# A change to a kernel

A Trainium2 kernel in raw Bass. Each change is traced through the code before it is run; then its result is given, and at the end why.

## The inputs

From the reference program:

~~~python
kernel_name = 'mk_flamingo_gated_d1_seqx_r4_4389c5'
~~~

The reference program's inputs, by name, type and shape:

~~~text
x: float32 [8, 256, 256]
ctx_1024: float32 [8, 256, 256]
mask_BxS2_bf1: bool [8, 256]
mask_BxSxS2_bf1: bool [8, 256, 256]
g_xattn: float32 [1]
g_ffn: float32 [1]
L0_xattn_Wq: float32 [256, 256]
L0_xattn_Wk: float32 [256, 256]
L0_xattn_Wv: float32 [256, 256]
L0_xattn_Wo: float32 [256, 256]
L0_xattn_bo: float32 [256]
L0_ffn_clip_x: float32 [1]
L0_ffn_clip_down: float32 [1]
L0_ffn_w_gate: float32 [704, 256]
L0_ffn_w_up: float32 [704, 256]
L0_ffn_w_down: float32 [256, 704]
~~~

## The kernel

This version passes the check below. Parts that the changes do not touch are left out, as marked.

~~~python
from contextlib import ExitStack
import concourse.bass as bass
from concourse import mybir
P = 128
ALU = mybir.AluOpType
ACT = mybir.ActivationFunctionType
AX = mybir.AxisListType
F32 = mybir.dt.float32
BF16 = mybir.dt.bfloat16
U8 = mybir.dt.uint8
MAGIC = 12582912.0
QMAX = 127.0
MASKED = 1e30
EPS = 1e-5
class Chain:
    def __init__(self, engine, sem):
        self.engine, self.sem, self.base, self.n = engine, sem, 0, 0
    def then(self, instruction):
        instruction.then_inc(self.sem, 1)
        self.n += 1
        return self.base + self.n
    def wait(self):
        self.engine.wait_ge(self.sem, self.base + self.n)
    def step(self, instruction):
        self.then(instruction)
        self.wait()
    def loop(self, i, per_iteration):
        self.before = self.base + self.n
        self.per = per_iteration
        self.base, self.n = self.before + i * per_iteration, 0
    def end(self, iterations):
        assert self.n == self.per, (self.n, self.per)
        self.base, self.n = self.before + iterations * self.per, 0
def flamingo_block(nc, x, ctx_in, mask_rows, mask_full, g_xattn, g_ffn, Wq, Wk, Wv, Wo, bo,
                   clip_x, clip_down, w_gate, w_up, w_down, out):
    B, S, E = x.shape
    I = w_gate.shape[0]
    H = 16
    D = E // H
    EC = E // P
    QC = S // P
    NT = B * QC
    T = B * S
    IC = -(-I // P)
    ILAST = I - (IC - 1) * P
    GROUPS = H // 4
    TERM_GROUPS = ((0, 3, 0), (3, 2, 1), (5, 1, 2))
    HI, MID, LO = (0, 2), (1, 1), (2, 0)
    KR = 6 * D
    KM = KR + 2
    HH = H // 2
    NCH = 4
    CW = T // NCH
    CT = CW // P
    PE_AT = {("pv", 3): H + 1, "max_tr": 1, ("back", 3): H + 3, ("pv", 0): 5, "att_tr": H + 5, "out": H + 7,
             ("pv", 1): 9, "next_max_tr": 9, ("back", 0): 11, ("pv", 2): 13, ("back", 1): 13, ("back", 2): H}
    DVE_AT = {("rec", 0): 12, ("div", 0): 13, ("rec", 1): 14, ("div", 1): 14, ("rec", 2): H, ("div", 2): H + 1,
              ("div", 3): H + 5, ("rec", 3): H + 4, "residual": H + 8, ("stats", 0): H + 10, ("stats", 1): H + 11,
              "means": H + 12}
    ACT_AT = {("ot", 3): H + 1, "max": 1, ("ot", 0): 7, "att": H + 5, ("ot", 1): 11, "next_max": 9, ("ot", 2): 13}
    POOL_CHUNKS, DVE_CHUNKS = (1, 4), (0, 2, 3, 5)
    SCALE = float(D) ** -0.5
    assert E == 2 * P and S == 2 * P and D == 16 and CW == 512
    scratch = nc.dram_tensor("qk_parts", (B, 2, 3, E, S), BF16).ap()
    x_dram = x.rearrange("b (c p) e -> p (b c) e", p=P)
    ctx_dram = ctx_in.rearrange("b (c p) e -> p (b c) e", p=P)
    out_dram = out.rearrange("b (c p) e -> p (b c) e", p=P)
    with ExitStack() as stack:
        def sb(name, shape, dt=F32):
            return stack.enter_context(nc.sbuf_tensor(name, shape, dt))
        def pb(name, shape, dt=F32):
            return stack.enter_context(nc.psum_tensor(name, shape, dt))
        def sem(name):
            return stack.enter_context(nc.semaphore(name))
# ... lines 75 to 118 left out
        w_scale_x = sb("w_scale_x", [P, 2 * IC])
        h_max = sb("h_max", [P, NCH * IC])
        big = sb("big", [P, IC * T])
        words = 2 * H * S // 2
# ... lines 123 to 127 left out
        arena = sb("arena", [P, 8192])
        used = [0]
        def part(size, first=False):
            used[0] = size if first else used[0] + size
            assert used[0] <= 8192
            return arena[:, used[0] - size:used[0]]
# ... lines 134 to 191 left out
        poison_sum, x_over_scale, last_hat = sem("poison_sum"), sem("x_over_scale"), sem("last_hat")
        xq_ready, xq_tr, xq_t_ready = sem("xq_ready"), sem("xq_tr"), sem("xq_t_ready")
        pool_h_done, up_copied, pool_x = sem("pool_h_done"), sem("up_copied"), sem("pool_x")
# ... lines 195 to 199 left out
        dve_chain, pool_chain = sem("dve_chain"), sem("pool_chain")
        G, CLIP, TG, EXPC, SIG = (scal[:, n:n + 2] for n in (0, 2, 4, 6, 8))
        AMAX, S_X, INV_X, HMAX, S_H, INV_H, OUT_S, PSUM_, PALL, TMP, TMP2 = (scal[:, n:n + 1] for n in range(10, 21))
        block = stack.enter_context(nc.Block())
        def tiles(b):
            return slice(QC * b, QC * b + QC) if isinstance(b, int) else bass.ds(b * QC, QC)
        def tile(t):
            return slice(t, t + 1) if isinstance(t, int) else bass.ds(t, 1)
        def at_head(places, h, b, p, first=False, ahead=True):
            return [(what, b - 1, 1 - p) if at >= H else (what, b, p) for what, at in places.items()
                    if at == h + H and not first or at == h and (ahead or "next" not in what)]
        def leftover(places):
            return [what for what, at in sorted(places.items(), key=lambda x: x[1]) if at >= H]
        def w_load(queue, n, w):
            queue.dma_start(w_rows[:, n], w.rearrange("(c p) e -> p c e", p=P)).then_inc(w_in[n], 16)
        def ctx_load(queue, b):
            if b >= 2:
                queue.wait_ge(ct_done, b - 1)
            queue.dma_start(ctx_rows[:, b % 2], ctx_dram[:, tiles(b)]).then_inc(c_in[b % 2], 16)
        def product_free(n, c):
            if c in POOL_CHUNKS:
                return pool_h_done, 2 * n + (c // 3 + 1)
            return h_done, 4 * n + (DVE_CHUNKS.index(c) + 1)
        def hats(n):
            return v_all[:, n * CT:(n + 1) * CT].rearrange("p t e -> p (t e)")
        def alone(engine):
            engine.sem_inc(carrier, 1)
        def pairs(engine, first, last, step):
            with engine.Fori(0, (last - first + 1) // 2) as i:
                step(i * 2 + first, first % 2, i)
                step(i * 2 + (first + 1), 1 - first % 2, i)
        @block.sync
        def _(sp):
            def x_load(b):
                if b >= 2:
                    sp.wait_ge(x_in[b % 2], 16 * (b // 2))
                sp.dma_start(x_rows[:, tiles(b)], x_dram[:, tiles(b)]).then_inc(x_in[b % 2], 16)
# ... lines 237 to 259 left out
            def stack_load(b, p, half):
                h = slice(HH * half, HH * half + HH)
                parts_of = [scratch[tile(b), w].rearrange("a k (d h) s -> (a k d) h s", h=H) for w in range(2)]
                done = stack_in[p][half]
                for at, n, k in TERM_GROUPS:
                    sp.dma_start(q_st[at * D:(at + n) * D, p, h], parts_of[0][0:n * D, h]).then_inc(done, 16)
                    sp.dma_start(k_st[at * D:(at + n) * D, p, h], parts_of[1][k * D:(k + n) * D, h]
                                 ).then_inc(done, 16)
            def max_rows(b, p, half):
                sp.wait_ge(mp_done, 2 * b + half + 1)
                for k in range(2):
                    sp.dma_start(q_st[KR + k:KR + k + 1, p, HH * half:HH * half + HH],
                                 max_parts[:, half, k]).then_inc(max_in[half], 16)
# ... lines 273 to 286 left out
            for p in range(2):
                sp.wait_ge(parts_out[p], 16 + 16 * B // 2)
            def step(b, p, i=None, ahead=True, after=True):
                max_rows(b, p, 1)
                if after:
                    sp.wait_ge(s_done, H * b + HH)
                    stack_load(b + 2, p, 0)
                if ahead:
                    max_rows(b + 1, 1 - p, 0)
                if after:
                    sp.wait_ge(s_done, H * b + H)
                    stack_load(b + 2, p, 1)
# ... lines 299 to 312 left out
        def _(pool):
# ... lines 314 to 324 left out
            def rstd(y, var, v, t, out):
                alone(pool)
                chain.step(pool.tensor_scalar(v, var, EPS, None, ALU.add))
                chain.step(pool.tensor_tensor(y, v, minus_half[:], ALU.pow))
                chain.step(pool.tensor_tensor(t, v, y, ALU.mult))
                chain.step(pool.tensor_tensor(v, t, y, ALU.mult))
                alone(pool)
                chain.step(pool.tensor_scalar(t, v, -0.5, 1.5, ALU.mult, ALU.add))
                alone(pool)
                return pool.tensor_tensor(out, y, t, ALU.mult)
            def project_rstd(b, p, i=None):
                pool.wait_ge(stats_done, b + 1)
                rstd(rs1[:, p], mv1[:, p, :, 1], newton[:, 0], newton[:, 1], rs1[:, p]).then_inc(rstd_done, 1)
            def lo_parts(b, p):
                for w in range(2):
                    pool.wait_ge(mid_done, 2 * b + w + 1)
                    pool.tensor_tensor(parts[:, p, w, LO[w]], resid[:, p, w], parts[:, p, w, MID[w]],
                                       ALU.subtract).then_inc(lo_done, 1)
            def project(b, p, i=None):
                project_rstd(b + 3, 1 - p)
                lo_parts(b, p)
# ... lines 346 to 350 left out
            pool.wait_ge(ones_rows, 1)
            with pool.Fori(0, 2) as i:
                chain.loop(i, 10)
                project(i * 2, 0)
                project(i * 2 + 1, 1)
            chain.end(2)
            def v_copy(b, p):
                alone(pool)
                pool.tensor_copy(v_cur[:, p, :, :, 0:D],
                                 v_all[:, tiles(b)].rearrange("p c (h d) -> p c h d", h=H)).then_inc(v_ready, 1)
            def max_split(b, half):
                pool.wait_ge(mf_done, 2 * b + half + 1)
                alone(pool)
                chain.step(pool.tensor_copy(max_parts[:, half, 0], max_f[:, half]))
                pool.tensor_tensor(max_parts[:, half, 1], max_f[:, half], max_parts[:, half, 0],
                                   ALU.subtract).then_inc(mp_done, 1)
            def second_rstd(b):
                pool.wait_ge(means_done, b + 1)
                alone(pool)
                rstd(newton[:, 2], mv2_now[:, :, 1], newton[:, 0], newton[:, 1], rs2[:, tiles(b)]).then_inc(rs2_ready, 1)
            def hat(b):
                pool.wait_ge(v_ready, b + 1)
                pool.wait_ge(rs2_ready, b + 2)
                for c in range(QC):
                    t = tile(b * QC + c)
                    done = pool.tensor_scalar(v_all[:, t].squeeze(1), x_rows[:, t].squeeze(1), mv2_now[:, c, 0:1],
                                              rs2[:, t], ALU.subtract, ALU.mult)
                done.then_inc(hat_done, 1)
            def step(b, p, i=None, first=False, early=False, ahead=True):
                if not first:
                    pool.wait_ge(max_in[1], 32 * b)
                max_split(b, 1)
# ... lines 383 to 385 left out
                if ahead:
                    if not first:
                        pool.wait_ge(pv_done, GROUPS * b)
                    v_copy(b + 1, 1 - p)
                if not early:
                    hat(b - 2)
                if ahead:
                    pool.wait_ge(max_in[0], 32 * (b + 1))
                    max_split(b + 1, 0)
                if not first:
                    second_rstd(b - 1)
            project(4, 0)
# ... lines 398 to 416 left out
            def over_scale(n):
                pool.tensor_scalar(xq[:, n % 2].rearrange("p t e -> p (t e)"), hats(n), INV_X, MAGIC, ALU.mult, ALU.add
                                   ).then_inc(pool_x, 1)
# ... lines 420 to 422 left out
            over_scale(2)
            for n in range(NCH):
                for m, c in enumerate(POOL_CHUNKS):
                    pool.wait_ge(silu_done, n * IC + c + 4)
                    pool.wait_ge(up_copied, 2 * n + m + 1)
                    pool.tensor_tensor(h_all[:, c, n * CW:(n + 1) * CW], up_scaled[:], silu[:, 1], ALU.mult
                                       ).then_inc(pool_h_done, 1)
                    if n == 0 and m == 0:
                        pool.wait_ge(xq_ready, 2)
                        over_scale(3)
# ... lines 433 to 437 left out
        def _(act):
# ... lines 439 to 443 left out
            def weight_copy(n):
                act.wait_ge(w_tr, n + 1)
                src = spare[n % 2][:].rearrange("p (c f) -> p c f", c=EC)
                if n < 2:
                    for c in range(EC):
                        done = act.activation(w_t[:, n, c].rearrange("p (d h) -> p d h", d=D),
                                              src[:, c].rearrange("p (h d) -> p d h", d=D), ACT.Copy)
                else:
                    done = act.activation(w_t[:, n], src, ACT.Copy)
                done.then_inc(w_ready, 1)
            def xt_copy(b, p):
                act.wait_ge(xt_done, b + 1)
                act.activation(xn_t[:, p], bank_b[:, p], ACT.Copy).then_inc(xn_t_ready, 1)
# ... lines 457 to 480 left out
            def max_copy(b, half, start=False):
                act.wait_ge(mt_done, 2 * b + half + 1)
                if not start:
                    act.wait_ge(mp_done, 2 * b + half - 1)
                act.activation(max_f[:, half], bank_m[0:HH, 0:S], ACT.Copy).then_inc(mf_done, 1)
# ... lines 486 to 488 left out
            def round_weights(first, last):
                if last > first:
                    act.wait_ge(w_scaled, 1)
                for rows, n, r in weight_pieces[first:last]:
                    act.activation(rows, rows, ACT.Identity, scale=w_inv[0:r, n:n + 1], bias=magic[0:r]
                                   ).then_inc(w_rounded, 1)
            def mask_biases(b):
                act.wait_ge(mask_in, 16)
                t = bass.ds(b * (2 * QC), 2 * QC)
                act.activation(mask_bias[:, t], mask_u8[:, t], ACT.Identity, scale=MASKED, bias=minus_masked[:]
                               ).then_inc(mask_ready, 1)
            def project_and_mask(b, p, j):
                project(b, p, j)
                mask_biases(b)
# ... lines 503 to 513 left out
            def exp(b, h, start):
                act.wait_ge(s_done, H * b + h + 1)
                if not (start and h < HH):
                    act.wait_ge(pv_done, GROUPS * b + h // 4 - 1)
                act.activation(p_buf[:, h % HH], bank_a[:, h % 2].rearrange("p (c s) -> p c s", c=QC), ACT.Exp,
                               scale=SCALE).then_inc(exp_done, 1)
            def ot_copy(b, g, start=False):
                act.wait_ge(pv_done, GROUPS * b + g + 1)
                if not start:
                    act.wait_ge(ot_tr, GROUPS * b + g - 1)
                act.activation(o_t[:, g % 2], bank_o[:, 0:S], ACT.Copy).then_inc(ot_done, 1)
            def att_copy(b):
                act.wait_ge(at_tr, b + 1)
                act.activation(att_t[:], bank_m[:].rearrange("p (c s) -> p c s", c=EC), ACT.Copy
                               ).then_inc(at_done, 1)
            def ffn_weights(n):
                act.wait_ge(wq_tr, n + 1)
                bank = bank_b[:, n % 2].bitcast(BF16)
                if n < 6:
                    g, c = n // 3, 2 * (n % 3)
                    w = min(2 * P, I - c * P)
                    act.activation(wgu_t[:, g, :, c * P:c * P + w],
                                   bank[:, 0:2 * EC * P].rearrange("p (k f) -> p k f", k=EC)[:, :, 0:w],
                                   ACT.Copy).then_inc(wq_ready, 1)
                elif n < 9:
                    c = 2 * (n - 6)
                    w = 2 if n < 8 else 1
# ... lines 541 to 544 left out
            def other(what, b, start=False):
                if what == "max":
                    max_copy(b, 1, start)
                elif what == "next_max":
                    max_copy(b + 1, 0)
                elif what == "att":
                    att_copy(b)
                else:
                    ot_copy(b, what[1], start and what[1] < 2)
            def step(b, p, i=None, first=False, ahead=True):
                for h in range(H):
                    exp(b, h, first)
                    for what, of, _ in at_head(ACT_AT, h, b, p, first, ahead):
                        other(what, of, first)
                    if not ahead and h >= HH:
                        ffn_weights(h - HH)
            step(0, 0, first=True)
# ... lines 562 to 576 left out
            def xq_copy(n):
                act.wait_ge(xq_tr, n + 1)
                act.activation(xq_t[:, :, bass.ds(n * CW, CW)],
                               bank_m[:].bitcast(BF16).rearrange("p (k t) -> p k t", k=EC), ACT.Copy
                               ).then_inc(xq_t_ready, 1)
            def silus(n, copy=True):
                for c in range(IC):
# ... lines 584 to 589 left out
                    if c in POOL_CHUNKS:
                        act.wait_ge(up_done, u + 1)
                        act.activation(up_scaled[:], bank_a[:, 0], ACT.Copy, scale=w_scale_x[:, IC + c:IC + c + 1]
                                       ).then_inc(up_copied, 1)
                    if c == 3 and copy:
                        xq_copy(n + 1)
            act.activation(xq[:, 1].rearrange("p t e -> p (t e)"), hats(1), ACT.Identity, scale=INV_X, bias=magic[:]
                           ).then_inc(x_over_scale, 1)
            xq_copy(0)
            with act.Fori(0, NCH - 1) as n:
                silus(n)
            silus(3, copy=False)
            act.wait_ge(h_scale_ready, 1)
            with act.Fori(0, NCH) as n:
                for q in range(CT):
                    t = n * CT + q
# ... lines 606 to 609 left out
        def _(dve):
# ... lines 611 to 617 left out
            def stats(b, p, j):
                dve.wait_ge(x_in[p], j * 16 + 16)
                alone(dve)
                for c in range(QC):
                    chain.then(dve.bn_stats(stats1[:, p, c], x_rows[:, tile(b * QC + c)]))
                chain.wait()
                alone(dve)
                for c in range(QC):
                    done = dve.bn_aggr(mv1[:, p, c], stats1[:, p, c])
                done.then_inc(stats_done, 1)
            def normalise(b, p):
                dve.wait_ge(rstd_done, b + 1)
                for c in range(QC):
                    done = dve.tensor_scalar(xn[:, p, c], x_rows[:, tile(b * QC + c)].squeeze(1),
                                             mv1[:, p, c, 0:1], rs1[:, p, c:c + 1], ALU.subtract, ALU.mult)
                done.then_inc(xn_ready, 1)
            def ctx_copy(b, p):
                dve.wait_ge(ct_done, b + 1)
                dve.tensor_copy(ctx_t[:, p], bank_b[:, 2 + p]).then_inc(ctx_t_ready, 1)
            def maxima(b, p, h, bank):
                dve.wait_ge(a_done, H * b + h + 1)
                dve.tensor_reduce(neg_max[:, p, :, h], bank.rearrange("p (c s) -> p c s", c=QC),
                                  axis=AX.X, op=ALU.max, negate=True).then_inc(max_done, 1)
            def project(b, p, j, xs=True, st=True, heads=None):
                if xs:
                    normalise(b + 2, p)
                if st:
                    stats(b + 3, 1 - p, j + 1 + p)
                for w in range(2):
                    dve.wait_ge(hi_done, 2 * b + w + 1)
                    dve.tensor_tensor(resid[:, p, w], bank_a[:, w], parts[:, p, w, HI[w]], ALU.subtract
                                      ).then_inc(res_done, 1)
                    if heads:
                        maxima(0, 0, heads[w], bank_m[:])
                if heads:
                    maxima(0, 0, heads[2], bank_m[:])
                if xs:
                    ctx_copy(b + 2, p)
                if heads:
                    maxima(0, 0, heads[3], bank_m[:])
            def mask_sums(n):
                dve.wait_ge(mask_in, 16)
                t = bass.ds(n * (NT // 4), NT // 4)
                chain.then(dve.tensor_reduce(mask_sum[:, t], mask_u8[:, t], axis=AX.X, op=ALU.add))
            def weight_amax(g):
                dve.wait_ge(ffn_w_in, 80)
                chain.then(dve.tensor_reduce(w_amax[:, bass.ds(g * IC, IC - 1)], wgu_rows[:, tile(g), 0:IC - 1].squeeze(1),
                                             axis=AX.X, op=ALU.max, apply_absolute_value=True))
                chain.then(dve.tensor_reduce(w_amax[0:ILAST, bass.ds(g * IC + (IC - 1), 1)],
                                             wgu_rows[0:ILAST, tile(g), IC - 1].squeeze(1),
                                             axis=AX.X, op=ALU.max, apply_absolute_value=True))
            chain.step(dve.memset(w_amax[:], 1.0))
            chain.then(dve.memset(h_max[:], 0.0))
            stats(0, 0, 0)
            normalise(0, 0)
            stats(1, 1, 0)
            normalise(1, 1)
            ctx_copy(0, 0)
            stats(2, 0, 1)
            ctx_copy(1, 1)
            with dve.Fori(0, 2) as i:
                chain.loop(i, 8)
                project(i * 2, 0, i)
                mask_sums(i * 2)
                project(i * 2 + 1, 1, i)
                mask_sums(i * 2 + 1)
                weight_amax(i)
            chain.end(2)
            dve.wait_ge(pad_in, 16)
            dve.tensor_copy(pad_f[:], pad_u8[:]).then_inc(pad_ready, 1)
            chain.wait()
            dve.tensor_reduce(mask_all[:], mask_sum[:], axis=AX.X, op=ALU.min).then_inc(all_ready, 1)
            project(4, 0, 2, heads=range(0, 4))
            chain.step(dve.tensor_reduce(w_amax[:, 2 * IC:], wd_rows[:], axis=AX.X, op=ALU.max, apply_absolute_value=True))
            chain.step(dve.tensor_scalar(w_scale[:], w_amax[:], 1.0 / QMAX, None, ALU.mult))
            dve.reciprocal(w_inv[:], w_scale[:]).then_inc(w_scaled, 1)
            project(5, 1, 2, st=False, heads=range(4, 8))
            dve.wait_ge(tanhs, 2)
            dve.tensor_scalar(tg_bo[:], tg_bo[:], TG[:, 0:1], None, ALU.mult).then_inc(tg_ready, 1)
            chain.step(dve.tensor_scalar(EXPC, EXPC, 1.0, None, ALU.add))
            chain.then(dve.reciprocal(SIG, EXPC))
            dve.wait_ge(full_counted, 1)
            chain.step(dve.tensor_tensor(poison[:], mask_sum[:], bank_o[:, 0:NT], ALU.min))
            chain.step(dve.reciprocal(poison[:], poison[:]))
            chain.step(dve.tensor_scalar(poison[:], poison[:], 0.0, None, ALU.mult))
            dve.tensor_reduce(PSUM_, poison[:], axis=AX.X, op=ALU.add).then_inc(poison_sum, 1)
            dve.tensor_scalar(gate_x[:], poison[:], TG[:, 0:1], None, ALU.add).then_inc(gate_ready, 1)
            dve.tensor_copy(full_rows[:], bank_o[:, NT:NT + 1]).then_inc(full_ready, 1)
            project(6, 0, 3, xs=False, st=False, heads=range(8, 12))
            project(7, 1, 3, xs=False, st=False, heads=range(12, 16))
            rows = bank_m[:, 0:QC * P].rearrange("p (c h x) -> p c h x", c=QC, h=4)
            def reciprocals(b, g):
                dve.wait_ge(ot_tr, GROUPS * b + g + 1)
                chain.then(dve.reciprocal(rec[:, g % 2], rows[:, :, :, D]))
            def divide(b, p, g):
                chain.wait()
                dve.tensor_tensor(att[:, p, :, 4 * D * g:4 * D * (g + 1)].rearrange("p c (h d) -> p c h d", h=4),
                                  rows[:, :, :, 0:D],
                                  rec[:, g % 2].unsqueeze(3).to_broadcast([P, QC, 4, D]), ALU.mult
                                  ).then_inc(nrm_done, 1)
            def residual(b):
                dve.wait_ge(x_res_ready, b + 1)
                dve.wait_ge(wo_done, b + 1)
                for c in range(QC):
                    t = tile(b * QC + c)
                    done = dve.scalar_tensor_tensor(x_rows[:, t].squeeze(1), bank_m[:, c * E:(c + 1) * E],
                                                    gate_x[:, t], x_rows[:, t].squeeze(1), ALU.mult, ALU.add)
                done.then_inc(x2_done, 1)
            def row_stats(b, c):
                dve.wait_ge(x2_done, b + 1)
                alone(dve)
                chain.then(dve.bn_stats(stats2[:, c], x_rows[:, tile(b * QC + c)]))
            def row_means(b):
                chain.wait()
                if isinstance(b, int):
                    dve.wait_ge(rs2_ready, b + 1)
                    if b:
                        dve.wait_ge(hat_done, b)
                else:
                    dve.wait_ge(hat_done, b)
                alone(dve)
                for c in range(QC):
                    done = dve.bn_aggr(mv2_now[:, c], stats2[:, c])
                done.then_inc(means_done, 1)
            def row_maxima(b):
                dve.wait_ge(hat_done, b + 1)
                dve.tensor_reduce(row_max[:, tiles(b)], v_all[:, tiles(b)], axis=AX.X, op=ALU.max,
                                  apply_absolute_value=True).then_inc(row_done, 1)
            def last_row_maxima():
                dve.wait_ge(means_done, B)
                dve.wait_ge(v_ready, B)
                for c in range(QC):
                    chain.then(dve.tensor_scalar(v_all[:, (B - 1) * QC + c], x_rows[:, (B - 1) * QC + c], mv2_now[:, c, 0:1], None,
                                                 ALU.subtract))
                chain.wait()
                dve.tensor_reduce(row_max[:, tiles(B - 1)], v_all[:, tiles(B - 1)], axis=AX.X, op=ALU.max, apply_absolute_value=True
                                  ).then_inc(row_done, 1)
            def whole_weights(u):
                ranges = ((wgu_b[:, :, 0:IC - 1], wgu_rows[:, :, 0:IC - 1]),
                          (wgu_b[0:ILAST, :, IC - 1], wgu_rows[0:ILAST, :, IC - 1]), (wd_b[:], wd_rows[:]))
                if u == 0:
                    dve.wait_ge(w_rounded, 2 * IC + EC)
                    for whole, rounded in ranges:
                        chain.then(dve.tensor_scalar(whole, rounded, -MAGIC, None, ALU.add))
                if u == 2:
                    chain.wait()
                    for whole, _ in ranges:
                        done = dve.tensor_scalar(whole, whole, QMAX, -QMAX - 1, ALU.min, ALU.max)
                    done.then_inc(w_whole, 1)
                if u == 3:
                    for c in range(EC):
                        done = dve.tensor_scalar(wd_diag[:, c], ident_f[:], w_scale[:, 2 * IC + c:2 * IC + c + 1],
                                                 None, ALU.mult)
                    done.then_inc(diag_ready, 1)
            def other(what, b, p):
                if what == "residual":
                    residual(b)
                elif what == "means":
                    row_means(b)
                elif what[0] == "stats":
                    row_stats(b, what[1])
                elif what[0] == "rec":
                    reciprocals(b, what[1])
                else:
                    divide(b, p, what[1])
            def step(b, p, first=False, early=False, ahead=True):
                for h in range(H):
                    for what, of, q in at_head(DVE_AT, h, b, p, first):
                        other(what, of, q)
                    if h == H - 2 and not early:
                        row_maxima(b - 2)
                    if ahead:
                        maxima(b + 1, 1 - p, h, bank_b[:, h % 4])
                    elif h % 2:
                        whole_weights(h // 2)
            step(0, 0, first=True, early=True)
            step(1, 1, early=True)
            with dve.Fori(0, 2) as i:
                chain.loop(i, 12)
                step(i * 2 + 2, 0)
                step(i * 2 + 3, 1)
            chain.end(2)
            step(6, 0)
            step(7, 1, ahead=False)
            for what in leftover(DVE_AT):
                if what == "residual":
                    row_maxima(B - 2)
                other(what, 7, 1)
            last_row_maxima()
            dve.wait_ge(diag_done, 1)
            chain.step(dve.tensor_reduce(PALL, bank_o[:, E:E + P], axis=AX.X, op=ALU.add))
            chain.then(dve.tensor_tensor(SIG[:, 0:1], SIG[:, 0:1], PALL, ALU.add))
            dve.tensor_copy(wd_scale[:], bank_o[:, 0:E]).then_inc(wd_scale_ready, 1)
            dve.wait_ge(rs2_ready, B + 1)
            dve.wait_ge(row_done, B)
            last = slice((B - 1) * QC, B * QC)
            chain.step(dve.tensor_tensor(row_max[:, last], row_max[:, last], rs2[:, last], ALU.mult))
            dve.tensor_reduce(TMP, row_max[:], axis=AX.X, op=ALU.max).then_inc(amax_part, 1)
            dve.wait_ge(amax_spread, 1)
            chain.step(dve.tensor_reduce(AMAX, bank_m[:, 0:P], axis=AX.X, op=ALU.max))
            chain.step(dve.tensor_scalar(S_X, AMAX, SIG[:, 0:1], 1.0 / QMAX, ALU.mult, ALU.mult))
            dve.reciprocal(INV_X, S_X).then_inc(scale_ready, 1)
            dve.wait_ge(scale_ready, 1)
            def quantise(n, a):
                dve.wait_ge(xq_tr, n)
                if isinstance(n, int):
                    dve.wait_ge(x_over_scale, 1)
                else:
                    dve.wait_ge(pool_x, n - 1)
                chain.then(dve.tensor_scalar(xq_b[:], xq[:, tile(a)].squeeze(1), -MAGIC, QMAX, ALU.add, ALU.min))
            def clip():
                chain.wait()
                dve.tensor_scalar(xq_b[:], xq_b[:], -QMAX - 1, None, ALU.max).then_inc(xq_ready, 1)
            chain.step(dve.tensor_scalar(xq[:, 0].rearrange("p t e -> p (t e)"), hats(0), INV_X, MAGIC, ALU.mult, ALU.add))
            chain.then(dve.tensor_scalar(xq_b[:], xq[:, 0], -MAGIC, QMAX, ALU.add, ALU.min))
            chain.then(dve.tensor_scalar(w_scale_x[:], w_scale[:, 0:2 * IC], S_X, None, ALU.mult))
            clip()
            quantise(1, 1)
            clip()
            up_banks = (bank_b[:, 3], bank_a[:, 0], bank_a[:, 1])
            dve.wait_ge(pad_zero, 2)
            MAX_PAIRS = ((0, 2), (1, 3), (4, 5))
            def h_maxima(n, pair):
                c, d = MAX_PAIRS[pair]
                for m in (c, d):
                    if m in POOL_CHUNKS:
                        dve.wait_ge(pool_h_done, 2 * n + m // 3 + 2)
                    else:
                        dve.wait_ge(h_done, 4 * n + DVE_CHUNKS.index(m) + 3)
                chain.then(dve.tensor_reduce(h_max[:, bass.ds(n * IC + 2 * pair, 2)],
                                             h_all[:, c:d + 1:d - c, bass.ds(n * CW, CW)], axis=AX.X, op=ALU.max,
                                             apply_absolute_value=True))
            def products(n, ahead=False):
                for c, pair in zip(DVE_CHUNKS, (None, None, 0, 1)):
                    r, u = (P if c < IC - 1 else ILAST), n * IC + c
                    dve.wait_ge(up_done, u + 1)
                    dve.wait_ge(silu_done, u + 4)
                    dve.scalar_tensor_tensor(h_all[0:r, c, bass.ds(n * CW, CW)], up_banks[c % 3][0:r],
                                             w_scale_x[0:r, IC + c:IC + c + 1], silu[0:r, c % 3],
                                             ALU.mult, ALU.mult).then_inc(h_done, 1)
                    if pair is not None:
                        h_maxima(n, pair)
                    if ahead and c == 3:
                        quantise(n + 2, n)
                    if ahead and c == IC - 1:
                        clip()
                h_maxima(n, 2)
            with dve.Fori(0, 2) as n:
                chain.loop(n, IC // 2 + 1)
                products(n, ahead=True)
            chain.end(2)
            products(2)
            products(3)
            chain.wait()
            dve.tensor_reduce(TMP2, h_max[:], axis=AX.X, op=ALU.max).then_inc(amax_part, 1)
            dve.wait_ge(amax_spread, 2)
            chain.step(dve.tensor_reduce(HMAX, bank_m[:, 0:P], axis=AX.X, op=ALU.max))
            chain.step(dve.tensor_scalar(S_H, HMAX, SIG[:, 1:2], 1.0 / QMAX, ALU.mult, ALU.mult))
            dve.reciprocal(INV_H, S_H).then_inc(h_scale_ready, 1)
            chain.step(dve.tensor_scalar(OUT_S, S_H, TG[:, 1:2], None, ALU.mult))
            chain.then(dve.tensor_scalar(wd_scale[:], wd_scale[:], OUT_S, None, ALU.mult))
            def whole(b):
                def round_tile(i):
                    dve.wait_ge(y_rounded, i + 1)
                    dve.tensor_scalar(hq[:, :, i * P:(i + 1) * P], h_round[:, i % CT], -MAGIC, None, ALU.add
                                      ).then_inc(y_free, 1)
                def clip_tile(i):
                    t = slice(i * P, (i + 1) * P)
                    dve.wait_ge(y_free, i + CT + 1)
                    dve.tensor_scalar(hq[:, :, t], hq[:, :, t], QMAX, -QMAX - 1, ALU.min, ALU.max
                                      ).then_inc(hq_ready, 1)
                i = b * QC
                round_tile(i)
                if b == 0:
                    clip_tile(i)
                round_tile(i + 1)
                if b:
                    clip_tile(i)
                clip_tile(i + 1)
            def scale_down(b):
                if b == 0:
                    chain.wait()
                dve.wait_ge(down_done, b + 1)
                dve.tensor_tensor(v_all[:, tiles(b)], bank_b[:, b % 4].rearrange("p (c e) -> p c e", c=QC),
                                  wd_scale[:].unsqueeze(1).to_broadcast([P, QC, E]), ALU.mult
                                  ).then_inc(y_scaled, 1)
            for b in range(B):
                whole(b)
                if b >= 2:
                    scale_down(b - 2)
            scale_down(B - 2)
            scale_down(B - 1)
            dve.wait_ge(y_scaled, B + 4)
            dve.tensor_tensor(x_rows[:, tiles(B - 1)], x_rows[:, tiles(B - 1)], v_all[:, tiles(B - 1)], ALU.add
                              ).then_inc(out_last, 1)
        @block.tensor
        def _(pe):
            mm, tr = nc.tensor.matmul, nc.tensor.transpose
            pe.wait_ge(idents, 4)
            def weight_tr(n):
                pe.wait_ge(w_in[n], 16)
                for k in range(EC):
                    for f in range(EC):
                        done = tr(spare[n % 2][:, k * E + f * P:k * E + (f + 1) * P],
                                  w_rows[:, n, f, k * P:(k + 1) * P], ident_f[:])
                done.then_inc(w_tr, 1)
            def x_tr(b, p, j):
                pe.wait_ge(xn_ready, b + 1)
                for k in range(EC):
                    for c in range(QC):
                        done = tr(bank_b[:, p, k * S + c * P:k * S + (c + 1) * P],
                                  xn[:, p, c, k * P:(k + 1) * P], ident_f[:])
                done.then_inc(xt_done, 1)
                pe.wait_ge(c_in[p], 16 * j + 16)
                for k in range(EC):
                    for c in range(QC):
                        done = tr(bank_b[:, 2 + p, k * S + c * P:k * S + (c + 1) * P],
                                  ctx_rows[:, p, c, k * P:(k + 1) * P], ident_f[:])
                done.then_inc(ct_done, 1)
            def max_tr(b, p, half, used):
                pe.wait_ge(*used)
                pe.wait_ge(max_done, H * b + HH * (half + 1))
                for c in range(QC):
                    done = tr(bank_m[0:HH, c * P:(c + 1) * P], neg_max[:, p, c, HH * half:HH * (half + 1)],
                              ident_f[:])
                done.then_inc(mt_done, 1)
                return mf_done, 2 * b + half + 1
            def early_scores(h):
                if h % HH == 0:
                    pe.wait_ge(stack_in[0][h // HH], 96)
                if h == HH:
                    pe.wait_ge(mf_done, 1)
                if h:
                    pe.wait_ge(max_done, h)
                else:
                    pe.wait_ge(w_ready, 4)
                    pe.wait_ge(mask_ready, B // 2)
                for c in range(QC):
                    to = bank_m[:, c * S:(c + 1) * S]
                    mm(to, q_st[0:KR, 0, h, c * P:(c + 1) * P], k_st[0:KR, 0, h], start=True, stop=False)
                    done = mm(to, ident_b[:], mask_bias[:, c], start=False, stop=True)
                done.then_inc(a_done, 1)
            def project(b, p, j, ahead=True, heads=None):
                for w, (src, ready, done) in enumerate(((xn_t, xn_t_ready, q_done), (ctx_t, ctx_t_ready, k_done))):
                    pe.wait_ge(ready, b + 1)
                    pe.wait_ge(res_done, 2 * b + w + 1)
                    for f in range(EC):
                        for k in range(EC):
                            last = mm(bank_a[:, w, f * S:(f + 1) * S], w_t[:, w, k, f * P:(f + 1) * P],
                                      src[:, p, k * S:(k + 1) * S], start=(k == 0), stop=(k == EC - 1))
                    last.then_inc(done, 1)
                    if heads:
                        early_scores(heads[w])
                pe.wait_ge(v_stored, b + 1)
                if heads and b == 6:
                    pe.wait_ge(gate_ready, 1)
                    pe.wait_ge(full_ready, 1)
                for c in range(QC):
                    for k in range(EC):
                        last = mm(bank_o[:, c * E:(c + 1) * E], ctx_t[:, p, k * S + c * P:k * S + (c + 1) * P],
                                  w_t[:, 2, k], start=(k == 0), stop=(k == EC - 1))
                last.then_inc(v_done, 1)
                if heads:
                    early_scores(heads[2])
                if ahead:
                    x_tr(b + 2, p, j + 1)
                if heads:
                    early_scores(heads[3])
            weight_tr(0)
            weight_tr(1)
            x_tr(0, 0, 0)
            pe.wait_ge(w_ready, 1)
            weight_tr(2)
            x_tr(1, 1, 0)
            pe.wait_ge(w_ready, 3)
            with pe.Fori(0, 2) as i:
                project(i * 2, 0, i)
                project(i * 2 + 1, 1, i)
            weight_tr(3)
            project(4, 0, 2, heads=range(0, 4))
            project(5, 1, 2, heads=range(4, 8))
            pe.wait_ge(pad_ready, 1)
            pe.wait_ge(all_ready, 1)
            pe.wait_ge(v_stored, 7)
            tr(bank_o[:, 0:NT], pad_f[:], ident_f[0:NT, 0:NT])
            mm(bank_o[:, NT:NT + 1], ones_f[:], mask_all[:], start=True, stop=True).then_inc(full_counted, 1)
            used = max_tr(0, 0, 0, (w_ready, 4))
            project(6, 0, 3, ahead=False, heads=range(8, 12))
            project(7, 1, 3, ahead=False, heads=range(12, 16))
            pe.wait_ge(ones_rows, 1)
            def ffn_weights(n):
                if n == 0:
                    pe.wait_ge(w_whole, 1)
                    pe.wait_ge(max_done, B * H)
                bank = bank_b[:, n % 2].bitcast(BF16)
                if n >= 2:
                    pe.wait_ge(wq_ready, n - 1)
                if n < 6:
                    g = n // 3
                    for k in range(EC):
                        for a in range(2):
                            c = 2 * (n % 3) + a
                            r = P if c < IC - 1 else ILAST
                            done = tr(bank[:, (2 * k + a) * P:(2 * k + a) * P + r],
                                      wgu_b[0:r, g, c, k * P:(k + 1) * P], ident_b[0:r, 0:r])
                else:
                    cs = ((0, 1), (2, 3), (4,), (5,))[n - 6]
                    for a, c in enumerate(cs):
                        r = P if c < IC - 1 else ILAST
                        for f in range(EC):
                            done = tr(bank[0:r, a * E + f * P:a * E + (f + 1) * P],
                                      wd_b[:, f, c * P:c * P + r], ident_b[:])
                done.then_inc(wq_tr, 1)
            def attend(masked):
                def scores_for_max(b, p, j, h):
                    if h % HH == 0:
                        pe.wait_ge(stack_in[p][h // HH], 96 * j + 96)
                    pe.wait_ge(max_done, H * b + h - 3)
                    for c in range(QC):
                        to = bank_b[:, h % 4, c * S:(c + 1) * S]
                        done = mm(to, q_st[0:KR, p, h, c * P:(c + 1) * P], k_st[0:KR, p, h], start=True,
                                  stop=not masked)
                        if masked:
                            done = mm(to, ident_b[:], mask_bias[:, tile(b * QC + c)].squeeze(1), start=False, stop=True)
                    done.then_inc(a_done, 1)
                def scores_for_exp(b, p, h, start=False):
                    if h % HH == 0:
                        pe.wait_ge(max_in[h // HH], 32 * b + 32)
                    if not (start and h < 2):
                        pe.wait_ge(exp_done, H * b + h - 1)
                    for k in range(QC):
                        to = bank_a[:, h % 2, k * S:(k + 1) * S]
                        done = mm(to, k_st[0:KM, p, h, k * P:(k + 1) * P], q_st[0:KM, p, h], start=True,
                                  stop=not masked)
                        for c in range(QC if masked else 0):
                            done = mm(to[:, c * P:(c + 1) * P],
                                      mask_bias[:, tile(b * QC + c), k * P:(k + 1) * P].squeeze(1), ident_b[:],
                                      start=False, stop=(c == QC - 1))
                    done.then_inc(s_done, 1)
                def product_with_v(b, p, g, start=False):
                    if g == 0:
                        pe.wait_ge(v_ready, b + 1)
                    pe.wait_ge(exp_done, H * b + 4 * g + 4)
                    if not start:
                        pe.wait_ge(ot_done, GROUPS * b + g)
                    for k in range(QC):
                        for n in range(4):
                            h = 4 * g + n
                            done = mm(bank_o[n * 2 * D:(n + 1) * 2 * D, 0:S], v_cur[:, p, k, h],
                                      p_buf[:, h % HH, k], start=(k == 0), stop=(k == QC - 1))
                    done.then_inc(pv_done, 1)
                def back_tr(b, g, used):
                    pe.wait_ge(*used)
                    pe.wait_ge(ot_done, GROUPS * b + g + 1)
                    for c in range(QC):
                        done = tr(bank_m[:, c * P:(c + 1) * P], o_t[:, g % 2, c * P:(c + 1) * P], ident_f[:])
                    done.then_inc(ot_tr, 1)
                    return nrm_done, GROUPS * b + g + 1
                def att_tr(b, p, used):
                    pe.wait_ge(*used)
                    for f in range(EC):
                        for c in range(QC):
                            done = tr(bank_m[:, f * S + c * P:f * S + (c + 1) * P],
                                      att[:, p, c, f * P:(f + 1) * P], ident_f[:])
                    done.then_inc(at_tr, 1)
                    return at_done, b + 1
                def project_out(b, used):
                    pe.wait_ge(*used)
                    pe.wait_ge(at_done, b + 1)
                    for c in range(QC):
                        for f in range(EC):
                            done = mm(bank_m[:, c * E:(c + 1) * E], att_t[:, f, c * P:(c + 1) * P], w_t[:, 3, f],
                                      start=(f == 0), stop=(f == EC - 1))
                    done.then_inc(wo_done, 1)
                    return x2_done, b + 1
                def other(what, b, p, used, start=False):
# ... lines 1094 to 1101 left out
                    if what[0] == "back":
                        return back_tr(b, what[1], used)
                    product_with_v(b, p, what[1], start and what[1] == 0)
                    return used
                def step(b, p, j, used, first=False, ahead=True):
                    for h in range(H):
                        scores_for_exp(b, p, h, first)
                        if ahead:
                            scores_for_max(b + 1, 1 - p, j + p, h)
                        for what, of, q in at_head(PE_AT, h, b, p, first, ahead):
                            used = other(what, of, q, used, first)
                        if not ahead and h >= H // 2:
                            ffn_weights(h - H // 2)
                    return used
                def last_used(b):
                    at, what = max((at, what) for what, at in PE_AT.items() if what[0] == "back" and at < H)
                    return nrm_done, GROUPS * (b - 1) + what[1] + 1
                pe.wait_ge(res_done, 2 * B + 2)
                pe.wait_ge(v_stored, B + 1)
                used = step(0, 0, 0, (mf_done, 1), first=True)
                with pe.Fori(0, 3) as i:
                    b = i * 2 + 1
                    used = step(b, 1, i, last_used(b))
# ... lines 1125 to 1133 left out
            full = pe.value_load(full_rows[0:1, 0:1], min_val=0, max_val=P * S)
            with pe.If(full == P * S):
                used = attend(False)
            with pe.Else():
                attend(True)
            pe.wait_ge(*used)
            def spread(to, column):
                return tr(to, column.to_broadcast([P, P]), ident_f[:])
# ... lines 1142 to 1149 left out
            def xq_transpose(n):
                pe.wait_ge(xq_ready, n + 1)
                bank = bank_m[:].bitcast(BF16)
                for k in range(EC):
                    for t in range(CT):
                        done = tr(bank[:, k * CW + t * P:k * CW + (t + 1) * P], xq_b[:, t, k * P:(k + 1) * P],
                                  ident_b[:])
                done.then_inc(xq_tr, 1)
            xq_transpose(0)
            up_banks = (bank_b[:, 3], bank_a[:, 0], bank_a[:, 1])
            def gate_up(n, ahead=True):
                pe.wait_ge(xq_t_ready, n + 1)
                for c in range(IC):
                    r, u = (P if c < IC - 1 else ILAST), n * IC + c
                    for g, (to, free, done) in enumerate((
# ... lines 1165 to 1171 left out
                        last.then_inc(done, 1)
                    if ahead and c == 2:
                        xq_transpose(n + 1)
            with pe.Fori(0, NCH - 1) as n:
                gate_up(n)
            gate_up(NCH - 1, ahead=False)
            pe.wait_ge(amax_part, 2)
            spread(bank_m[:, 0:P], TMP2).then_inc(amax_spread, 1)
            def down(n, p, i=None):
                for q in range(2):
                    b = n * 2 + q
                    pe.wait_ge(y_scaled, b + 1)
                    for c in range(QC):
                        pe.wait_ge(hq_ready, b * QC + c + 1)
                        for f in range(IC):
                            last = mm(bank_b[:, 2 * p + q, c * E:(c + 1) * E],
                                      hq[:, f, bass.ds(b * S + c * P, P)], wd_t[:, f],
                                      start=(f == 0), stop=(f == IC - 1))
                    last.then_inc(down_done, 1)
            pe.wait_ge(pad_zero, 2)
            pairs(pe, 0, 3, down)
_INS = ['x', 'ctx_1024', 'mask_BxS2_bf1', 'mask_BxSxS2_bf1', 'g_xattn', 'g_ffn', 'L0_xattn_Wq', 'L0_xattn_Wk',
        'L0_xattn_Wv', 'L0_xattn_Wo', 'L0_xattn_bo', 'L0_ffn_clip_x', 'L0_ffn_clip_down', 'L0_ffn_w_gate',
        'L0_ffn_w_up', 'L0_ffn_w_down']
def kernel(**inputs):
    import numpy as _np
    import concourse.bacc as _bacc
    from concourse import mybir as _mybir
    from concourse.bass_utils import run_bass_kernel_spmd as _run
    nc = _bacc.Bacc("TRN2", target_bir_lowering=False, num_devices=1)
    arrays, args = {}, []
    for name in _INS:
# ... lines 1204 to 1207 left out
        args.append(nc.dram_tensor(f"in_{name}", a.shape, _mybir.dt.from_np(a.dtype), kind="ExternalInput").ap())
    shape = inputs['x'].shape
    out = nc.dram_tensor("out_0", shape, _mybir.dt.float32, kind="ExternalOutput").ap()
# ... lines 1211 to 1214 left out
~~~

## The check

Each version is built for the chip and then run in the instruction-level simulator with its race detector on. The run must end, and the outputs must be finite and agree with the reference within bounds. A version can fail by a data race, a semaphore race, a deadlock, NaN or inf, wrong values, a read of memory that it has not written, or a refusal by the build. The simulator fills memory that was never written with NaN and refuses most reads of bytes that still belong to an earlier tile. The race detector takes semaphore waits and drains, with what follows from them, as order. Queue order serves between TensorE's matmuls and transposes, except in the row-tile case below; on another engine it does not order a compute instruction's write after an earlier compute instruction's read, whatever the distance. It also counts as data races, when nothing orders them, two engines on one PSUM bank and 32-partition quadrant, reads included; two matmuls from different row tiles of one tiling mode into one bank and quadrant; and two Pool instructions in which different Q7 cores both read or both write the same 16 partitions, the cores being counted from each operand's start partition. A wait on an engine's compute instruction covers its earlier compute instructions. Most reads of SBUF or PSUM bytes last written under another tensor's name are refused, padding included.

## Change 1, to the kernel above

~~~diff
--- before.py
+++ after.py
@@ -820,7 +820,7 @@
             dve.wait_ge(scale_ready, 1)
             def quantise(n, a):
                 dve.wait_ge(xq_tr, n)
-                if isinstance(n, int):
+                if n == 1:
                     dve.wait_ge(x_over_scale, 1)
                 else:
                     dve.wait_ge(pool_x, n - 1)
@@ -848,26 +848,24 @@
                                              h_all[:, c:d + 1:d - c, bass.ds(n * CW, CW)], axis=AX.X, op=ALU.max,
                                              apply_absolute_value=True))
             def products(n, ahead=False):
-                for c, pair in zip(DVE_CHUNKS, (None, None, 0, 1)):
+                for c, pair in zip(DVE_CHUNKS, (None, 2, 0, 1)):
                     r, u = (P if c < IC - 1 else ILAST), n * IC + c
                     dve.wait_ge(up_done, u + 1)
                     dve.wait_ge(silu_done, u + 4)
                     dve.scalar_tensor_tensor(h_all[0:r, c, bass.ds(n * CW, CW)], up_banks[c % 3][0:r],
                                              w_scale_x[0:r, IC + c:IC + c + 1], silu[0:r, c % 3],
                                              ALU.mult, ALU.mult).then_inc(h_done, 1)
-                    if pair is not None:
+                    if pair == 2 and n:
+                        h_maxima(n - 1, 2)
+                    elif pair in (0, 1):
                         h_maxima(n, pair)
                     if ahead and c == 3:
                         quantise(n + 2, n)
                     if ahead and c == IC - 1:
                         clip()
-                h_maxima(n, 2)
-            with dve.Fori(0, 2) as n:
-                chain.loop(n, IC // 2 + 1)
-                products(n, ahead=True)
-            chain.end(2)
-            products(2)
-            products(3)
+            for n in range(NCH):
+                products(n, ahead=n < 2)
+            h_maxima(NCH - 1, 2)
             chain.wait()
             dve.tensor_reduce(TMP2, h_max[:], axis=AX.X, op=ALU.max).then_inc(amax_part, 1)
             dve.wait_ge(amax_spread, 2)
~~~

### Trace

1. The diff, in order.
   - `quantise`: the test `isinstance(n, int)` becomes `n == 1`. It selects between a wait on `x_over_scale` and one on `pool_x`, before a read of `xq` and a write of `xq_b`.
   - `products`: the pair tuple becomes `(None, 2, 0, 1)`. Pair 2 (chunks 4, 5) of n-1 now runs after chunk 2's product of n, and the call at the end of `products` goes. It touches `h_all`, `h_max`, `h_done`, `pool_h_done` and `dve_chain`.
   - The loop: `dve.Fori(0, 2)` with `chain.loop`/`chain.end` plus two calls become four unrolled calls, `ahead=n < 2`, with `h_maxima(NCH - 1, 2)` after them.

2. `quantise` call by call. The calls are `quantise(1, 1)`, then from `products` `quantise(2, 0)` and `quantise(3, 1)`. The loop variable is now a Python int, so the old test would have sent all three to `x_over_scale`; the new one sends only the first.
   - n=2 waits `xq_tr` ≥ 2 and `pool_x` ≥ 1, which `over_scale(2)` gives. n=3 waits `xq_tr` ≥ 3 and `pool_x` ≥ 2, which `over_scale(3)` gives.
   - The slots agree: `over_scale` writes `xq[:, n % 2]`, slots 0 and 1, and the reads take `tile(0)` and `tile(1)`, which become `slice(0,1)` and `slice(1,2)`.
   - The write of `xq_b` follows PE's transposes through `xq_tr` ≥ n: `xq_transpose(0..n-1)` have ended. The buffer is free.

3. Can the `xq` hand-off lock up? `over_scale(3)` sits behind `pool.wait_ge(xq_ready, 2)`, and both `clip()` calls before the loop give that. `xq_transpose(2)` runs in `gate_up(1)` and needs `xq_ready` 3, given by the clip of `products(0)`. `xq_transpose(3)` in `gate_up(2)` needs 4, given by `products(1)`. None of these clips stands behind a product whose input needs that same transpose, so no cycle appears.

4. What do the offsets in `h_maxima` mean? `dve.wait_ge(h_done, 4 * n + DVE_CHUNKS.index(m) + 3)` asks for 4 at n=0 for chunk 2, while three products have been issued when pair 0 runs. Two increments must therefore come from elsewhere, in unprinted lines. `product_free` confirms it: with a base of 2, chunk 0's `4n + 1` means 4n-1 products, exactly the product three chunks back in the three-slot `silu` ring. `pool_h_done` has a base of 1 in the same way: chunk 1's `2n + 1` means 2n Pool products. So index + 3 names precisely that chunk's product, and `2n + m // 3 + 2` precisely that Pool product.

5. The deferred pair by hand.
   - n=0: after chunk 2, `pair == 2 and n` is false and `elif pair in (0, 1)` is false; nothing is issued.
   - n=1: `h_maxima(0, 2)` waits `pool_h_done` ≥ 0 + 1 + 2 = 3, which is chunk 4 of n=0, and `h_done` ≥ 0 + 3 + 3 = 6, which is chunk 5 of n=0.
   - n=3: `h_maxima(2, 2)` waits 7 and 14. Twelve products plus 2 give 14.
   - After the loop: `h_maxima(3, 2)` waits 9 and 18. Eight Pool products plus 1, and sixteen DVE products plus 2, give them exactly.
   
   Every read therefore has a wait naming its own writer.

6. Can a later increment satisfy the deferred `h_done` wait early? At n=1 products 5 and 6 have been issued before the wait for 6. The products are all DVE's, and the Trainium skill's PSUM page calls VectorE's queue strict FIFO. A wait on an engine's compute instruction covers its earlier compute instructions, so counts beyond 6 also imply chunk 5 of n=0. `pool_h_done` likewise counts Pool products one by one. Neither wait becomes ambiguous through the move.

7. Can the deferral deadlock? At n=1 DVE waits for Pool's chunk 4 of n=0. Pool needs `silu_done` ≥ 8 and `up_copied` ≥ 2. ACT's slot for chunk 4 needs, by `product_free(0, 4)`, `pool_h_done` 2, chunk 1's product. Pool's only other wait is `xq_ready` 2, already given. None of these needs pair 2 or any DVE product after n=0, so DVE is released. Parts of `silus` and `gate_up` are left out; the printed waits show no dependence on the chain.

8. Did the old call at the end of `products(n)` carry an order that something else used? It made DVE wait for Pool's chunk 4 before `products(n+1)`. The following DVE product reads `up_banks[0]`, `bank_b[:, 3]`, and `silu[:, 0]`, each behind its own `up_done` and `silu_done`. Chunk 4's data, `up_scaled` and `silu[:, 1]`, are not touched by DVE. Products of n write columns `n * CW` onward of `h_all`, while the late reduce reads those of n-1. The bytes are disjoint.

9. The reduce's operands: `h_all[:, 4:6:1, ds(n * CW, CW)]` and `h_max[:, n * 6 + 4 .. n * 6 + 5]`. With n-1 the columns are 4–5, 10–11 and 16–17; the last call writes 22–23. All 24 columns are written once. The rows of chunk 5 past `ILAST` are covered by `dve.wait_ge(pad_zero, 2)` ahead of the loop. Shapes are as before, all in SBUF, which VectorE reads and writes.

10. The chain without `loop`. `then` adds one to `n`, and `wait` uses `base + n`, so straight code needs no rebasing. Counts per trip:
    - n=0: pair 0, quantise, pair 1, 3 in all.
    - n=1: pair 2 of 0, pair 0, quantise, pair 1, 4 in all.
    - n=2 and n=3: 3 each.
    - the tail: 1.
    
    The total is 14, the same as the old 4 + 4 + 3 + 3. `clip()` begins with `chain.wait()`, which comes after its `quantise`, so the in-place rewrite of `xq_b` is ordered. No `chain.end` remains that could see a wrong count.

11. The final reduction: `chain.wait()` stands after `h_maxima(NCH - 1, 2)`, so `dve.tensor_reduce(TMP2, h_max[:], ...)` sees every column. Its `amax_part` increment leads through `amax_spread` to `h_scale_ready`, so ACT's later pass over `h_all` is also ordered behind the last Pool product by the wait for 9.

12. Do the other engines rely on DVE looping? PE has `Fori(0, NCH - 1)` and ACT its own `Fori`; each is an engine's own, with counts in semaphores. DVE's totals on `h_done`, `xq_ready` and `dve_chain` are unchanged, so unrolling alters no count.

13. Weighing. No fault was found. The riskiest new access is the late read of chunks 4 and 5 of n-1, made while products of n are in flight. It is closed by `dve.wait_ge(pool_h_done, 2 * n + m // 3 + 2)` and its `h_done` partner, evaluated with n-1. The narrowed `quantise` test keeps the right producer for the unrolled trips. The forecast is that the version passes.

Verdict before the run: it passes the check (chance of passing: 92 in 100).

### Result

The version passed the check. It also gave the right result on a Trainium2 chip.

## Why change 1 passed

A near version failed with a data race:

~~~text
RaceCondition: Single-core race (core 0)
READ(arena) without proper synchronization with prior op WRITE(arena) which is Pool instruction #188, but this READ is only synchronized with Pool instructions through #187.
Prior Instruction I-838 :  PL TensorScalarPtr wait:S[xq_ready]>=1 out=[dt.float32@arena_set:[[8192, 128], [1, 1024]]] in=[dt.float32@v_all_set+2048:[[4096, 128], [1, 1024]], dt.float32@scal_set+12:[[24, 128], [1, 1]], 12582912] op0=AluOpType.mult reverse0=False op1=AluOpType.add reverse1=False apply_transpose=False is_tensor_scalar_addr=False is_scalar_tensor_tensor=False is_tensor_tensor_scan=False negate_second_output=False  update:S[pool_x]++1
[cut]
~~~

From that version to this one:

~~~diff
--- before.py
+++ after.py
@@ -821,5 +821,5 @@
             def quantise(n, a):
                 dve.wait_ge(xq_tr, n)
-                if isinstance(n, int):
+                if n == 1:
                     dve.wait_ge(x_over_scale, 1)
                 else:
~~~

The place most easily broken is the `xq` hand-off. Before the change, `products` ran inside `dve.Fori`, so `quantise(n + 2, n)` received a loop value, failed `isinstance(n, int)` and waited on `pool_x`. Unrolled, `n` is a Python int. The old test would then send `quantise(2, 0)` to `x_over_scale`, which ACT raises for `hats(1)` in slot 1 and which says nothing about Pool.

`if n == 1:` keeps that branch for the one call that needs it. `quantise(2, 0)` waits `pool_x` ≥ 1, raised by `over_scale(2)`.

The near version differs only in that test. Its message names a Pool write with `xq_ready>=1`, input `v_all_set+2048` (`hats(2)`, 8 tiles of 256), 1024 elements of `arena` and `pool_x` raised: `over_scale(2)` into slot 0. DVE was ordered only through Pool #187, and this write is #188. The reader's line is cut; it is likely `quantise(2, 0)`, since its `xq_tr` ≥ 2 and pair 0, made of DVE chunks only, bring no wait on that write.

The deciding rule is the check's: a read of what another engine wrote needs a semaphore path from its writer. The moved pair (4, 5) keeps its own waits, `pool_h_done` 3 and `h_done` 6 for its first run.

The trace in hindsight. The forecast was right. Step 2 decided it: it saw that the old test "would have sent all three to `x_over_scale`" and matched `pool_x` 1 to `over_scale(2)`, the write that the near run reported.

Step 4 is false in one inference: from a wait for 4 with three products issued, "Two increments must therefore come from elsewhere". Those numbers force only one; pair (4, 5), which before the change waits for 6 after four products, forces two, as does its last run after the change, which waits for 18 after sixteen.

Steps 4 and 7 rested on left-out lines for the base increments and for ACT's and PE's waits. The pass settles that the deferred pair does not hang.

To carry over. When an engine loop is unrolled into Python, check every test on the type of the loop variable: it can switch a call to another producer's semaphore, so match each call's wait to the instruction that wrote the slot it reads.
